# A change to a kernel

A Trainium2 kernel in raw Bass. Each change is traced through the code before it is run; then its result is given, and at the end why.

## The inputs

From the reference program:

~~~python
kernel_name = 'mk_gnn_resnorm_d1_gnn_r64_1f30db'
_drawn_inputs = setup_inputs
def setup_inputs(seed: int=0):
    np.random.seed(seed)
    _w = jnp.asarray
    def _rec_inputs():
        import jax
        import jax.numpy as jnp
        _gk = jax.random.key(seed)
        x = -0.0002117 + 1 * jax.random.normal(jax.random.fold_in(_gk, 1), (100000, 256), jnp.float32)
        src = jax.random.randint(jax.random.fold_in(_gk, 2), (25000,), 0, 100000, jnp.int32)
        dst = jnp.minimum((100000 * jax.random.uniform(jax.random.fold_in(_gk, 3), (25000,)) ** 2.0).astype(jnp.int32), 99999)
        _o = jnp.argsort(dst, stable=True)
        src = src[_o]
        dst = dst[_o]
        edge_weight = 3.40706e-05 + 0.0312496 * jax.random.normal(jax.random.fold_in(_gk, 12), (25000,), jnp.float32)
        return (x, src, dst, edge_weight)
    x, src, dst, edge_weight = _rec_inputs()
    def _L0_gnn_setup():
        import jax, jax.numpy as jnp
        import numpy as np
        N = 100000
        E = 50000
        C_IN = 256
        C_OUT = 256
        CONV_ORDER = 3
        key = jax.random.key(seed)
        k1, k2, k3, k4, k5 = jax.random.split(key, 5)
        x = jax.random.normal(k1, (N, C_IN), dtype=jnp.float32)
        edge_row = jax.random.randint(k2, (E,), 0, N, dtype=jnp.int32)
        edge_col = jax.random.randint(k3, (E,), 0, N, dtype=jnp.int32)
        edge_val = jax.random.normal(k4, (E,), dtype=jnp.float32) * (1.0 / 32.0)
        fan_in, fan_out = (C_IN, C_OUT)
        bound = 1.414 * np.sqrt(6.0 / (fan_in + fan_out))
        weight = jax.random.uniform(k5, (C_IN, C_OUT, 1 + CONV_ORDER), dtype=jnp.float32, minval=-bound, maxval=bound)
        return {'x': x, 'edge_row': edge_row, 'edge_col': edge_col, 'edge_val': edge_val, 'weight': weight}
    _L0_gnn_all = _L0_gnn_setup()
    _L0_gnn_in = {k: v for k, v in _L0_gnn_all.items() if k in ('weight',)}
    del _L0_gnn_all
    return {'x': x, 'src': src, 'dst': dst, 'edge_weight': edge_weight, 'L0_gnn_weight': _L0_gnn_in['weight']}
def setup_inputs(seed=0):
    import zlib
    import numpy as np
    out = dict(_drawn_inputs(seed))
    spreads = {}
    factors = {'edge_weight': 4.415}
    for name, (base, spread) in spreads.items():
        noise = np.random.default_rng([zlib.crc32(name.encode()), seed]).standard_normal(out[name].shape)
        drawn = base * np.exp(spread * noise) if base else spread * noise
        out[name] = jnp.asarray(drawn.astype(out[name].dtype))
    for name, factor in factors.items():
        out[name] = (out[name] * factor).astype(out[name].dtype)
    return out
~~~

## The kernel

This version passes the check below. Parts that the changes do not touch are left out, as marked.

~~~python
from contextlib import ExitStack
import concourse.bass as bass
from concourse import mybir
P = 128
F32 = mybir.dt.float32
F16 = mybir.dt.float16
BF16 = mybir.dt.bfloat16
I32 = mybir.dt.int32
ALU = mybir.AluOpType
ACT = mybir.ActivationFunctionType
EPS = 1e-5
UNROLL = 4
NOWHERE = 1 << 20
def step_done(eng, sems, it, j, back=0, by=1):
    times = it + (j - back) // len(sems) + 1
    if isinstance(times, int) and times <= 0:
        return
    eng.wait_ge(sems[(j - back) % len(sems)], times * by)
def gnn_program(nc, x, row, col, value, weight, out):
    N, C = x.shape
    E = row.shape[0]
    CO = weight.shape[1]
    HOPS = weight.shape[2] - 1
    KC = C // P
    TILES = -(-E // (P * UNROLL)) * UNROLL
    E_PAD = TILES * P
    STEPS = 2 * TILES
    ITS = STEPS // UNROLL
    PH = TILES // UNROLL
    ROWS = 2 * P
    DENSE = N // ROWS
    TAIL = N - DENSE * ROWS
    TAIL_P = TAIL // 2
    META = TILES + UNROLL
    NT = -(-N // P)
    EROWS = TILES // 2
    LO = 256
    HI = N // LO + 2
# ... lines 39 to 47 stand in the diff
    place_of = nc.dram_tensor("place_of", (NT * P, 1), I32, kind="Internal").ap()
    h2_cols = nc.dram_tensor("h2_cols", (E_PAD, C), F32, kind="Internal").ap()
    by_lo = nc.dram_tensor("by_lo", (E_PAD, REC), I32, kind="Internal").ap()
    by_row = nc.dram_tensor("by_row", (E_PAD, REC), I32, kind="Internal").ap()
    row_line = nc.dram_tensor("row_line", (E_PAD,), F32, kind="Internal").ap()
    with ExitStack() as ctx:
        def sb(name, shape, dt=F32):
            return ctx.enter_context(nc.sbuf_tensor(name, shape, dt))
        def sem(name):
            return ctx.enter_context(nc.semaphore(name))
        def sems(name, n=UNROLL):
            return [sem(f"{name}{i}") for i in range(n)]
        ident = sb("ident", [P, P])
        w_raw = sb("w_raw", [P, KC, CO * (HOPS + 1)])
        w_sb = sb("w_sb", [P, HOPS + 1, KC, CO])
        eps = sb("eps", [P, 1])
# ... lines 64 to 95 stand in the diff
        a_idx = sb("a_idx", [P, UNROLL, 3], I32)
        q_src = sb("q_src", [P, UNROLL], I32)
        q_got = sb("q_got", [P, UNROLL], I32)
# ... lines 99 to 110 stand in the diff
        mv = sb("mv", [P, 2, 2, 2])
        std = sb("std", [P, 2, 2])
        rstd = sb("rstd", [P, 2, 2])
# ... lines 114 to 120 left out
        ps_x = [ctx.enter_context(nc.psum_tensor(f"ps_x{i}", [P, 4, P], F32)) for i in range(2)]
        ps_y = [ctx.enter_context(nc.psum_tensor(f"ps_y{i}", [P, 2, CO], F32)) for i in range(2)]
        ps_h = [ctx.enter_context(nc.psum_tensor(f"ps_h{i}", [P, 4, P], F32)) for i in range(2)]
        ps_r = [ctx.enter_context(nc.psum_tensor(f"ps_r{i}", [P, 4, P], F32)) for i in range(2)]
        pads_set = sem("pads_set")
        edges_in = sem("edges_in")
        w_in = sem("w_in")
# ... lines 128 to 140 stand in the diff
        line_out = sem("line_out")
        table_out = sem("table_out")
        shifted = sem("shifted")
# ... lines 144 to 147 left out
        meta_ready = sem("meta_ready")
# ... lines 149 to 160 left out
        stats_ready = sems("stats_ready", 2)
# ... lines 162 to 184 left out
        def dense_nodes(d):
            return P if not isinstance(d, int) or d < DENSE else TAIL_P if d == DENSE else 0
# ... lines 187 to 192 left out
        def _(sp):
            sp.wait_ge(pads_set, 1)
            full = E // TILES
            for tile, a in ((row_in, row), (col_in, col), (val_in, value)):
                sp.dma_start(tile[0:full, :], a[0:full * TILES].rearrange("(p t) -> p t", t=TILES)
                             ).then_inc(edges_in, 16)
                sp.dma_start(tile[full:full + 1, 0:E - full * TILES],
                             a[full * TILES:E].rearrange("(o n) -> o n", o=1)).then_inc(edges_in, 16)
# ... lines 201 to 203 left out
            sp.dma_start(place_of.rearrange("(p t) o -> p (t o)", p=P), nowhere[:]).then_inc(table_out, 16)
            def dense(dit, jd):
                d = dit * 2 + jd
                fixed = isinstance(d, int)
                slot = (jd + 1) % 2
                if (not fixed or d + 1 <= DENSE) and not (fixed and d == 0):
                    step_done(sp, x_turned, dit, jd, 1)
                    if fixed and d + 1 == DENSE:
                        sp.dma_start(x_in[0:TAIL_P, slot], tail_of(x)).then_inc(x_landed[slot], 16)
                    else:
                        sp.dma_start(x_in[:, slot], dense_rows(x, d + 1)).then_inc(x_landed[slot], 16)
                if not fixed or d > 0:
                    step_done(sp, y_ready, dit, jd, 1)
                    if fixed and d - 1 == DENSE:
                        sp.dma_start(tail_of(out), y_out[0:TAIL_P, slot]).then_inc(y_stored[slot], 16)
                    else:
# ... lines 220 to 234 stand in the diff
            sp.dma_start(next_r[0:EROWS - 1], by_row[1:1 + (EROWS - 1) * 2 * P, :].rearrange(
                "(r n) w -> r n w", n=2 * P)).then_inc(records_in, 16)
            sp.dma_start(next_r[EROWS - 1:EROWS, 0:2 * P - 1], by_row[1 + (EROWS - 1) * 2 * P:E_PAD, :].rearrange(
                "(o n) w -> o n w", o=1)).then_inc(records_in, 16)
# ... lines 239 to 254 stand in the diff
                slot = (j - 1) % UNROLL
                if hop:
                    step_done(sp, h_row_ready, it, j, 1)
                    if hop == 1:
                        sp.dma_start(h1_rows[bass.ds((t - 1) * P, P), :], h_row[:, slot]).then_inc(h_stored[slot], 16)
                    else:
                        at = (t - 1 - TILES) * P
                        sp.dma_start(h2_rows[bass.ds(at, P), :], h_row[:, slot]).then_inc(h_stored[slot], 16)
                        sp.dma_start(h2_cols[bass.ds(at, P), :], hT[:, slot].rearrange("p k n -> p (k n)")
                                     ).then_inc(hT_stored[slot], 16)
            for j in range(UNROLL):
# ... lines 266 to 272 stand in the diff
                for j in range(UNROLL):
                    step(it, j, 1)
            for j in range(UNROLL):
# ... lines 276 to 287 stand in the diff
            sp.dma_start(h2_cols[E_PAD - P:E_PAD, :], hT[:, last].rearrange("p k n -> p (k n)")
                         ).then_inc(hT_stored[last], 16)
            for j in range(UNROLL):
                sp.wait_ge(h_stored[j], 16 * ITS)
                sp.wait_ge(hT_stored[j], 16 * PH)
            for jd in range(2):
                sp.wait_ge(x_turned[jd], (DENSE - jd) // 2 + 1)
                sp.wait_ge(y_summed[jd], (DENSE - jd) // 2 + 1)
            def load_h(i, slot):
                sp.dma_start(h1_in[:, slot], h1_rows[bass.ds(i * P, P), :]).then_inc(c_h_landed[slot], 16)
# ... lines 298 to 312 left out
            for j in range(UNROLL):
                sp.wait_ge(c_stored[j], 16 * PH)
        @block.gpsimd
        def _(pool):
            nc.gpsimd.memset(ident[:], 0.0)
            nc.gpsimd.memset(ones[:], 1.0).then_inc(consts_set, 1)
            nc.gpsimd.iota(counter_i[:], pattern=[[1, HI]], base=0, channel_multiplier=0).then_inc(counter_set, 1)
# ... lines 320 to 328 left out
            def go():
                pool.sem_inc(pool_goes, 1)
            def gather(dst_ap, rows, idx, limit, landed):
                nc.gpsimd.indirect_dma_start(
                    dst_ap, None, rows[:, :], bass.IndirectOffsetOnAxis(ap=idx, axis=0),
                    bounds_check=limit, oob_is_err=False).then_inc(landed, 16)
            def scatter(rows, idx, limit, src_ap, landed):
                nc.gpsimd.indirect_dma_start(
# ... lines 337 to 344 stand in the diff
                    for j in range(UNROLL):
                        sort(it, j, rows)
            pool.wait_ge(table_out, 16)
            def hop1(it, j):
                step_done(pool, h_summed, it, j, UNROLL)
                step_done(pool, staged, it, j)
                go()
# ... lines 352 to 358 left out
            for j in range(UNROLL):
                pool.wait_ge(t_landed[j], 16 * PH)
# ... lines 361 to 366 left out
            for j in range(UNROLL):
                pool.wait_ge(h_stored[j], 16 * PH)
# ... lines 369 to 382 left out
            for j in range(2):
                pool.wait_ge(y_stored[j], 16 * ((DENSE - j) // 2 + 1))
# ... lines 385 to 407 left out
        def _(pe):
            pe.wait_ge(setup_done, 2)
            pe.wait_ge(consts_set, 3)
            def turn_x(dit, jd):
                n = dense_nodes(dit * 2 + jd)
                if not n:
                    return
                step_done(pe, x_landed, dit, jd, by=16)
                step_done(pe, xT_ready, dit, jd, 2)
                for r in range(2):
                    for k in range(KC):
                        last = nc.tensor.transpose(ps_x[jd][:, 2 * r + k, 0:n],
                                                   x_in[0:n, jd, r, k * P:(k + 1) * P], ident[0:n, 0:n])
                last.then_inc(x_turned[jd], 1)
            def sum_y(dit, jd):
                n = dense_nodes(dit * 2 + jd)
                if not n:
                    return
                step_done(pe, xT_ready, dit, jd)
                step_done(pe, y_ready, dit, jd, 2)
                for r in range(2):
                    for k in range(KC):
                        last = nc.tensor.matmul(ps_y[jd][0:n, r], xT[:, jd, r, k, 0:n],
                                                w_sb[:, 0, k], start=(k == 0), stop=(k == KC - 1))
                last.then_inc(y_summed[jd], 1)
            def dense(dit):
                for jd in range(2):
                    sum_y(dit, jd)
# ... lines 436 to 461 stand in the diff
                for n, a in enumerate((col_r, tidx_r, row_r, val_r)):
                    last = nc.tensor.transpose(ps_r[half][:, n, 0:EROWS], a[:, half * P:(half + 1) * P],
                                               ident[0:EROWS, 0:EROWS])
            last.then_inc(meta_turned, 1)
            pe.wait_ge(meta_ready, 1)
            def turn_h(it, j):
# ... lines 468 to 470 left out
                for k in range(KC):
                    last = nc.tensor.transpose(ps_r[b][:, k], hT[:, (j - 1) % UNROLL, k], ident[:])
                last.then_inc(h_turned[(j - 1) % UNROLL], 1)
            def sum_h(it, j):
                step_done(pe, g_landed, it, j, by=16)
                step_done(pe, s_built, it, j)
                step_done(pe, hT_ready, it, j, 2)
                for k in range(KC):
# ... lines 479 to 501 stand in the diff
            step_done(pe, y_ready, DITS - 2, 1)
            for j in (UNROLL - 2, UNROLL - 1):
                step_done(pe, h_row_ready, ITS - 1, j)
            def turn_all(it, j):
                step_done(pe, c_x_landed, it - ITS, j, by=16)
                step_done(pe, c_h_landed, it - ITS, j, by=2 * 16)
                step_done(pe, h_row_ready, it, j, 2)
                for k in range(KC):
                    cols = slice(k * P, (k + 1) * P)
                    nc.tensor.transpose(ps_x[j % 2][:, k], x_dst[:, j, cols], ident[:])
                    last = nc.tensor.transpose(ps_x[j % 2][:, KC + k], h1_in[:, j, cols], ident[:])
                last.then_inc(h_turned[j], 1)
            def sum_all(it, j):
# ... lines 515 to 520 left out
                for n, lhsT in enumerate(operands):
                    last = nc.tensor.matmul(ps_y[b][:, 0], lhsT, w_sb[:, n // KC, n % KC],
                                            start=(n == 0), stop=(n == len(operands) - 1))
                last.then_inc(c_y_summed[slot], 1)
# ... lines 525 to 536 left out
        def _(act):
# ... lines 538 to 551 left out
            def norm(dit, jd):
# ... lines 553 to 557 left out
                for r in range(2):
                    last = nc.scalar.activation(y_out[0:n, jd, r], ps_y[jd][0:n, r], ACT.Identity,
                                                bias=nmr[0:n, jd, r:r + 1], scale=rstd[0:n, jd, r:r + 1])
                last.then_inc(y_ready[jd], 1)
            def dense(dit):
                for jd in range(2):
                    put_xT(dit + (jd + 1) // 2, (jd + 1) % 2)
                    deviation(dit, jd)
                    norm(dit, jd)
# ... lines 567 to 574 stand in the diff
                step_done(act, h_stored, it, j, 1 + UNROLL, by=16)
# ... lines 576 to 582 stand in the diff
                    deviation(dit, jd)
                else:
                    put_xT(dit + (jd + 1) // 2, (jd + 1) % 2)
                    put_h_row(it, j)
# ... lines 587 to 598 stand in the diff
                step_done(act, c_y_summed, it - ITS, j, UNROLL)
                nc.scalar.activation(cT[:, j], ps_x[j % 2][:], ACT.Copy).then_inc(h_row_ready[j], 1)
# ... lines 601 to 609 left out
            for jd in range(2):
                act.wait_ge(y_stored[jd], 16 * ((DENSE - jd) // 2 + 1))
# ... lines 612 to 621 left out
        def _(dve):
            nc.vector.memset(row_in[:], PAD_ROW)
            nc.vector.memset(col_in[:], 0)
            nc.vector.memset(val_in[:], 0.0)
            nc.vector.memset(nowhere[:], NOWHERE).then_inc(pads_set, 1)
# ... lines 627 to 632 stand in the diff
            dve.wait_ge(counter_set, 1)
            nc.vector.tensor_copy(counter[:], counter_i[:])
            nc.vector.tensor_copy(counter_h[:], counter_i[:]).then_inc(counter_set, 1)
            dve.wait_ge(edges_in, 6 * 16)
            dve.wait_ge(meta_cleared, 1)
            nc.vector.tensor_copy(rec[:, :, 0], row_in[:])
            nc.vector.tensor_copy(rec[:, :, 1], col_in[:])
            nc.vector.tensor_copy(rec[:, :, 2].bitcast(F32), val_in[:]).then_inc(digits_set, 1)
# ... lines 641 to 646 left out
            for k in range(KC):
                block_k = w_sb[:, 0, k, k * P:(k + 1) * P]
                last = nc.vector.tensor_tensor(block_k, block_k, ident[:], ALU.add)
            last.then_inc(setup_done, 1)
            dve.wait_ge(counter_set, 2)
            dve.wait_ge(digits_set, 1)
            def digits(n):
                if n == 0:
                    nc.vector.tensor_scalar(digit_i[:], rec[:, :, 0], LO - 1, None, ALU.bitwise_and
                                            ).then_inc(digits_set, 1)
                else:
# ... lines 658 to 673 stand in the diff
                total = ps_h[1].rearrange("p k n -> p (k n)")[:, 0:width]
                lower = ps_r[1].rearrange("p k n -> p (k n)")[:, 0:width]
                nc.vector.tensor_tensor_scan(upto[:, 0:width], ones_w[:, 0:width], total, 0.0,
                                             ALU.mult, ALU.add).then_inc(upto_set, 1)
                dve.wait_ge(upto_set, 3 * n + 1)
                nc.vector.tensor_tensor(upto[:, 0:width], upto[:, 0:width], total, ALU.subtract).then_inc(upto_set, 1)
# ... lines 680 to 699 stand in the diff
                    return
                step_done(dve, y_summed, dit, jd)
# ... lines 702 to 708 stand in the diff
                    return
# ... lines 710 to 749 stand in the diff
            nc.vector.tensor_copy(row_r[:], rec_r[:, :, 0]).then_inc(cols_f, 1)
            nc.vector.tensor_copy(col_r[:], rec_r[:, :, 1])
            nc.vector.tensor_copy(val_r[:], rec_r[:, :, 2].bitcast(F32))
            nc.vector.tensor_tensor(last_r[:], rec_r[:, :, 0], next_r[:, :, 0], ALU.not_equal).then_inc(shifted, 1)
            dve.wait_ge(shifted, 1)
            nc.vector.scalar_tensor_tensor(tidx_r[:], row_r[:], float(-NOWHERE), last_r[:],
                                           ALU.add, ALU.mult).then_inc(shifted, 1)
            dve.wait_ge(shifted, 2)
            nc.vector.tensor_scalar(tidx_r[:], tidx_r[:], float(NOWHERE), None, ALU.add).then_inc(cols_f, 1)
# ... lines 759 to 761 left out
            for half in range(2):
# ... lines 763 to 766 left out
                last = nc.vector.tensor_copy(v_col[:, tiles], ps_r[half][:, 3, 0:EROWS])
            last.then_inc(meta_ready, 1)
            dve.wait_ge(meta_ready, 1)
            def stage(it, j):
                step_done(dve, g_landed, it, j, UNROLL, by=16)
                step_done(dve, t_landed, it, j, UNROLL, by=16)
                nc.vector.tensor_copy(a_idx[:, j], meta[:, bass.ds(it * UNROLL + j, 1), 0:3].rearrange(
                    "p o n -> p (o n)")).then_inc(staged[j], 1)
            def ask_later(i, j):
                nc.vector.tensor_copy(q_src[:, j:j + 1], meta[:, bass.ds(i, 1), 0]).then_inc(q_used[j], 1)
            def use_place(it, j):
                i = it * UNROLL + (j - TILES)
                step_done(dve, q_landed, it - PH, j, by=16)
                nc.vector.scalar_tensor_tensor(v_col[:, bass.ds(i + TILES, 1)], q_got[:, j:j + 1], float(E_PAD),
                                               v_col[:, bass.ds(i, 1)], ALU.is_lt, ALU.mult)
                nc.vector.tensor_copy(h_idx[:, j:j + 1], q_got[:, j:j + 1])
                nc.vector.tensor_copy(meta[:, bass.ds(i, 1), 3], q_got[:, j:j + 1])
                ask_later(i + UNROLL, j)
            def build(it, j, hop):
                i = it * UNROLL + (j - (hop - 1) * TILES)
                if hop == 1:
                    step_done(dve, row_landed, it, j // 2, by=16)
                if hop == 2:
                    step_done(dve, q_used, it - PH + 1, j)
                nc.vector.tensor_scalar(S[:, j], row_b[:, bass.ds(i * P + 1, P)], r_col[:, bass.ds(i, 1)],
                                        v_col[:, bass.ds(i + (TILES if hop > 1 else 0), 1)],
                                        ALU.is_equal, ALU.mult)
                nc.vector.tensor_scalar(same[:, j], row_b[:, bass.ds(i * P + 1, P)], row_b[:, bass.ds(i * P, 1)],
                                        None, ALU.is_equal).then_inc(s_built[j], 1)
            def carry(it, j):
# ... lines 797 to 799 left out
                for k in range(KC):
                    last = nc.vector.scalar_tensor_tensor(
                        hT[:, j, k], same[:, j], hT[:, (j - 1) % UNROLL, k, P - 1:P], ps_h[j % 2][:, k],
                        ALU.mult, ALU.add)
# ... lines 804 to 852 stand in the diff
                nc.vector.tensor_copy(c_idx[:, j], meta[:, bass.ds(it * UNROLL + (j - STEPS), 1), 1:4].rearrange(
                    "p o n -> p (o n)")).then_inc(c_staged[j], 1)
            def c_measure(it, j):
# ... lines 856 to 858 left out
                step_done(dve, c_stored, it - ITS, j, 1 + UNROLL, by=16)
# ... lines 860 to 862 left out
            def c_factors(it, j):
# ... lines 864 to 867 left out
                nc.vector.scalar_tensor_tensor(nmr[:, b, 0:1], mv[:, b, 0, 0:1], -1.0, rstd[:, b, 0:1],
                                               ALU.mult, ALU.mult).then_inc(c_nmr_ready[slot], 1)
# ... lines 870 to 878 left out
            for j in range(UNROLL):
                dve.wait_ge(q_used[j], PH + 1)
                dve.wait_ge(hT_stored[j], 16 * PH)
# ... lines 882 to 894 left out
def kernel(**inputs):
# ... lines 896 to 905 left out
    shape = inputs['x'].shape
# ... lines 907 to 910 left out
~~~

## The check

Each version is built for the chip and then run in the instruction-level simulator with its race detector on. The run must end, and the outputs must be finite and agree with the reference within bounds. A version can fail by a data race, a semaphore race, a deadlock, NaN or inf, wrong values, a read of memory that it has not written, or a refusal by the build. The simulator fills memory that was never written with NaN and refuses most reads of bytes that still belong to an earlier tile.

## Change 1, to the kernel above

~~~diff
--- before.py
+++ after.py
@@ -39,9 +39,11 @@
     PAD_ROW = (HI - 1) * LO
     REC = 4
     FITS = ITS + PH
-    DITS = 2 * ITS
+    KITS = (PH - 1) // 2
+    SDITS = 2 * (KITS + PH)
+    DITS = SDITS + PH + 1
     assert C == 2 * P and CO == 2 * P and HOPS == 3 and TILES % UNROLL == 0
-    assert 2 * (DITS - 1) <= DENSE < 2 * DITS - 1 and TAIL % 2 == 0 and 0 < TAIL_P <= P
+    assert PH % 2 == 1 and DENSE == 2 * (DITS - 1) and TAIL % 2 == 0 and 0 < TAIL_P <= P
     assert N <= PAD_ROW < NOWHERE and LO <= 512 and HI <= 512
     h1_rows = nc.dram_tensor("h1_rows", (E_PAD, C), F32, kind="Internal").ap()
     h2_rows = nc.dram_tensor("h2_rows", (E_PAD, C), F32, kind="Internal").ap()
@@ -64,32 +66,44 @@
         ident_b = sb("ident_b", [P, P], BF16)
         ones = sb("ones", [P, P])
         below = sb("below", [P, P])
-        counter_i = sb("counter_i", [P, HI], I32)
-        counter = sb("counter", [P, HI])
-        counter_h = sb("counter_h", [P, HI], F16)
-        row_in = sb("row_in", [P, TILES], I32)
-        col_in = sb("col_in", [P, TILES], I32)
-        val_in = sb("val_in", [P, TILES])
-        rec = sb("rec", [P, TILES, REC], I32)
-        digit_i = sb("digit_i", [P, TILES], I32)
-        digit = sb("digit", [P, TILES])
-        hot = sb("hot", [P, UNROLL, HI], BF16)
-        counts = sb("counts", [P, HI])
-        upto = sb("upto", [P, HI])
-        ones_w = sb("ones_w", [P, HI])
-        place = sb("place", [P, HI])
-        picked = sb("picked", [P, HI])
+        row_b = sb("row_b", [P, 1 + E_PAD])
+        taken = [1 + E_PAD]
+        def early(shape, dt=F32):
+            each = 4 // mybir.dt.size(dt)
+            n = shape[1] * (shape[2] if len(shape) > 2 else 1)
+            taken[0] -= -(-n // each)
+            a = row_b[0:shape[0], taken[0]:taken[0] + -(-n // each)]
+            if dt != F32:
+                a = a.bitcast(dt)
+            return a.rearrange("p (a b) -> p a b", b=shape[2]) if len(shape) > 2 else a
+        counter_i = early([P, HI], I32)
+        counter = early([P, HI])
+        counter_h = early([P, HI], F16)
+        row_in = early([P, TILES], I32)
+        col_in = early([P, TILES], I32)
+        val_in = early([P, TILES])
+        rec = early([P, TILES, REC], I32)
+        digit_i = early([P, TILES], I32)
+        digit = early([P, 2 * TILES])
+        hot = early([P, 2 * UNROLL, HI], BF16)
+        counts = early([P, HI])
+        upto = early([P, HI])
+        ones_w = early([P, HI])
+        place = early([P, HI])
+        picked = early([P, HI])
+        matched = early([P, TILES])
+        rec_r = early([EROWS, 2 * P, REC], I32)
+        next_r = early([EROWS, 2 * P, REC], I32)
+        val_r = early([EROWS, 2 * P])
+        col_r = early([EROWS, 2 * P])
+        row_r = early([EROWS, 2 * P])
+        last_r = early([EROWS, 2 * P])
+        tidx_r = early([EROWS, 2 * P])
+        nowhere = early([P, NT], I32)
         place_f = sb("place_f", [P, UNROLL])
+        rank_f = sb("rank_f", [P, UNROLL])
         rec_idx = sb("rec_idx", [P, UNROLL], I32)
         rec_out = sb("rec_out", [P, UNROLL, REC], I32)
-        rec_r = sb("rec_r", [EROWS, 2 * P, REC], I32)
-        next_r = sb("next_r", [EROWS, 2 * P, REC], I32)
-        val_r = sb("val_r", [EROWS, 2 * P])
-        col_r = sb("col_r", [EROWS, 2 * P])
-        row_r = sb("row_r", [EROWS, 2 * P])
-        last_r = sb("last_r", [EROWS, 2 * P])
-        tidx_r = sb("tidx_r", [EROWS, 2 * P])
-        nowhere = sb("nowhere", [P, NT], I32)
         meta = sb("meta", [P, META, 4], I32)
         r_col = sb("r_col", [P, TILES])
         v_col = sb("v_col", [P, STEPS])
@@ -99,12 +113,12 @@
         h_idx = sb("h_idx", [P, UNROLL], I32)
         c_idx = sb("c_idx", [P, UNROLL, 3], I32)
         o_idx = sb("o_idx", [P, UNROLL], I32)
-        row_b = sb("row_b", [P, 1 + E_PAD])
         gath = sb("gath", [P, UNROLL, C])
         S = sb("S", [P, UNROLL, P])
         same = sb("same", [P, UNROLL, P])
         hT = sb("hT", [P, UNROLL, KC, P])
         h_row = sb("h_row", [P, UNROLL, C])
+        wait_pad = sb("wait_pad", [P, 1])
         x_in = sb("x_in", [P, 2, 2, C])
         xT = sb("xT", [P, 2, 2, KC, P])
         stats = sb("stats", [P, 2, 2, 6])
@@ -128,13 +142,13 @@
         consts_set = sem("consts_set")
         counter_set = sem("counter_set")
         digits_set = sem("digits_set")
-        hot_built = sems("hot_built")
-        hot_used = sems("hot_used")
+        hot_built = sems("hot_built", 2)
+        hot_used = sems("hot_used", 2)
         counts_read = sem("counts_read")
         based = sem("based")
         upto_set = sem("upto_set")
-        place_moved = sems("place_moved")
-        rec_staged = sems("rec_staged")
+        places_picked = sems("places_picked", 2)
+        rec_staged = sems("rec_staged", 2)
         rec_landed = sems("rec_landed")
         records_in = sem("records_in")
         cols_f = sem("cols_f")
@@ -220,15 +234,15 @@
                         sp.dma_start(dense_rows(out, d - 1), y_out[:, slot]).then_inc(y_stored[slot], 16)
             dense(0, 0)
             dense(0, 1)
-            with sp.Fori(1, PH) as it:
-                dense(it, 0)
-                dense(it, 1)
+            with sp.Fori(1, KITS + PH - 1) as dit:
+                dense(dit, 0)
+                dense(dit, 1)
             for j in range(UNROLL):
                 sp.wait_ge(rec_landed[j], 16 * PH)
             sp.dma_start(rec[:], by_lo.rearrange("(p t) w -> p t w", t=TILES)).then_inc(records_in, 16)
-            with sp.Fori(PH, ITS) as it:
-                dense(it, 0)
-                dense(it, 1)
+            with sp.Fori(KITS + PH - 1, SDITS) as dit:
+                dense(dit, 0)
+                dense(dit, 1)
             for j in range(UNROLL):
                 sp.wait_ge(rec_landed[j], 16 * ITS)
             sp.dma_start(rec_r[:], by_row.rearrange("(r n) w -> r n w", n=2 * P)).then_inc(records_in, 16)
@@ -239,16 +253,18 @@
             sp.wait_ge(cols_f, 1)
             sp.dma_start(row_line.rearrange("(r n) -> r n", n=2 * P), row_r[:]).then_inc(line_out, 16)
             sp.wait_ge(line_out, 16)
+            sp.wait_ge(meta_ready, 1)
             def load_rows(pair, half):
                 sp.dma_start(row_b[:, bass.ds(1 + pair * 2 * P, 2 * P)],
                              row_line[bass.ds(pair * 2 * P, 2 * P)].rearrange("(o n) -> o n", o=1).broadcast_to((P, 2 * P))
                              ).then_inc(row_landed[half], 16)
             load_rows(0, 0)
             load_rows(1, 1)
-            def step(it, j, hop, rows_too=True):
+            def step(it, j, hop, rows_too=True, with_dense=True):
                 t = it * UNROLL + j
                 if j % 2 == 0:
-                    dense(it + ITS, j // 2)
+                    if with_dense:
+                        dense(it + SDITS, j // 2)
                     if hop == 1 and rows_too:
                         step_done(sp, row_landed, it, j // 2, by=16)
                         load_rows(it * 2 + j // 2 + 2, j // 2)
@@ -266,7 +282,7 @@
                 if j:
                     step(0, j, 1)
                 else:
-                    dense(ITS, 0)
+                    dense(SDITS, 0)
                     step_done(sp, row_landed, 0, 0, by=16)
                     load_rows(2, 0)
             with sp.Fori(1, PH - 1) as it:
@@ -276,12 +292,9 @@
                 step(PH - 1, j, 1, False)
             for j in range(UNROLL):
                 step(PH, j, 2 if j else 1, False)
-            with sp.Fori(PH + 1, ITS - 2) as it:
-                for j in range(UNROLL):
-                    step(it, j, 2)
-            for it in (ITS - 2, ITS - 1):
-                for j in range(UNROLL):
-                    step(it, j, 2)
+            with sp.Fori(PH + 1, ITS) as it:
+                for j in range(UNROLL):
+                    step(it, j, 2, with_dense=False)
             last = UNROLL - 1
             step_done(sp, h_row_ready, ITS - 1, last)
             sp.dma_start(h2_rows[E_PAD - P:E_PAD, :], h_row[:, last]).then_inc(h_stored[last], 16)
@@ -337,8 +350,9 @@
                     rows[:, :], bass.IndirectOffsetOnAxis(ap=idx, axis=0), src_ap, None,
                     bounds_check=limit, oob_is_err=False).then_inc(landed, 16)
             def sort(it, j, rows):
-                step_done(pool, rec_staged, it, j)
-                go()
+                if j % 2 == 0:
+                    pool.wait_ge(rec_staged[j // 2], it + 1)
+                    go()
                 scatter(rows, rec_idx[:, j:j + 1], limit_places, rec_out[:, j], rec_landed[j])
             for first, rows in ((0, by_lo), (PH, by_row)):
                 with pool.Fori(first, first + PH) as it:
@@ -436,26 +450,36 @@
                     turn_x(dit + (jd + 1) // 2, (jd + 1) % 2)
             def wide(bank, width):
                 return bank.rearrange("p k n -> p (k n)")[:, 0:width]
-            def count(it, j, width, first):
-                step_done(pe, hot_built, it, j)
-                nc.tensor.matmul(wide(ps_h[0], width), ident_b[:], hot[:, j, 0:width],
-                                 start=first and j == 0, stop=True, skip_group_check=True
-                                 ).then_inc(hot_used[j], 1)
+            def count(half, times, width, first=False):
+                pe.wait_ge(hot_built[half], times)
+                for j in range(UNROLL):
+                    last = nc.tensor.matmul(wide(ps_h[0], width), ident_b[:], hot[:, half * UNROLL + j, 0:width],
+                                            start=first and j == 0, stop=True, skip_group_check=True)
+                last.then_inc(hot_used[half], 1)
             for n, width in ((0, LO), (1, HI)):
-                for j in range(UNROLL):
-                    count(n * PH, j, width, True)
-                with pe.Fori(n * PH + 1, (n + 1) * PH) as it:
-                    for j in range(UNROLL):
-                        count(it, j, width, False)
+                count(0, n * (KITS + 1) + 1, width, first=True)
+                if n == 0:
+                    turn_x(0, 0)
+                    count(1, 1, width)
+                    sum_y(0, 0)
+                    turn_x(0, 1)
+                    count(0, 2, width)
+                    sum_y(0, 1)
+                    turn_x(1, 0)
+                with pe.Fori(n == 0, KITS) as g:
+                    dit = g + n * (KITS + PH)
+                    count(1, g + n * KITS + 1, width)
+                    sum_y(dit, 0)
+                    turn_x(dit, 1)
+                    count(0, g + n * (KITS + 1) + 2, width)
+                    sum_y(dit, 1)
+                    turn_x(dit + 1, 0)
                 pe.wait_ge(counts_read, n + 1)
                 nc.tensor.matmul(wide(ps_h[1], width), ones[:], counts[:, 0:width], start=True, stop=True)
                 nc.tensor.matmul(wide(ps_r[1], width), below[:], counts[:, 0:width],
                                  start=True, stop=True).then_inc(based, 1)
-                if n == 0:
-                    turn_x(0, 0)
-                    dense(0)
-                with pe.Fori(n * PH + (n == 0), (n + 1) * PH) as it:
-                    dense(it)
+                with pe.Fori(n * (KITS + PH) + KITS, (n + 1) * (KITS + PH)) as dit:
+                    dense(dit)
             pe.wait_ge(cols_f, 2)
             pe.wait_ge(upto_set, 6)
             for half in range(2):
@@ -479,23 +503,27 @@
                     last = nc.tensor.matmul(ps_h[j % 2][:, k], gath[:, j, k * P:(k + 1) * P], S[:, j],
                                             start=True, stop=True)
                 last.then_inc(h_summed[j], 1)
-            def step(it, j, behind=True):
-                dit, jd = it + ITS, j // 2
-                if j % 2 == 0:
-                    sum_y(dit, jd)
-                else:
-                    turn_x(dit + (jd + 1) // 2, (jd + 1) % 2)
+            def step(it, j, behind=True, with_dense=True):
+                dit, jd = it + SDITS, j // 2
+                if with_dense:
+                    if j % 2 == 0:
+                        sum_y(dit, jd)
+                    else:
+                        turn_x(dit + (jd + 1) // 2, (jd + 1) % 2)
                 if behind:
                     turn_h(it, j)
                 sum_h(it, j)
             for j in range(UNROLL):
                 step(0, j, j > 0)
-            with pe.Fori(1, ITS - 2) as it:
+            with pe.Fori(1, PH - 1) as it:
                 for j in range(UNROLL):
                     step(it, j)
-            for it in (ITS - 2, ITS - 1):
+            for it in (PH - 1, PH):
                 for j in range(UNROLL):
                     step(it, j)
+            with pe.Fori(PH + 1, ITS) as it:
+                for j in range(UNROLL):
+                    step(it, j, with_dense=False)
             turn_h(ITS, 0)
             step_done(pe, xT_ready, DITS - 1, 0)
             step_done(pe, y_ready, DITS - 1, 0)
@@ -567,8 +595,8 @@
             act.wait_ge(setup_done, 2)
             put_xT(0, 0)
             dense(0)
-            with act.Fori(1, ITS) as it:
-                dense(it)
+            with act.Fori(1, SDITS) as dit:
+                dense(dit)
             def put_h_row(it, j):
                 slot = (j - 1) % UNROLL
                 step_done(act, h_turned, it, j, 1)
@@ -576,7 +604,7 @@
                 nc.scalar.activation(h_row[:, slot], ps_r[(j - 1) % 2][:, 0:KC].rearrange("p k n -> p (k n)"),
                                      ACT.Copy).then_inc(h_row_ready[slot], 1)
             def step(it, j, behind=True):
-                dit, jd = it + ITS, j // 2
+                dit, jd = it + SDITS, j // 2
                 if j % 2 == 0:
                     if behind:
                         put_h_row(it, j)
@@ -587,12 +615,15 @@
                     norm(dit, jd)
             for j in range(UNROLL):
                 step(0, j, j > 0)
-            with act.Fori(1, ITS - 2) as it:
+            with act.Fori(1, PH - 1) as it:
                 for j in range(UNROLL):
                     step(it, j)
-            for it in (ITS - 2, ITS - 1):
+            for it in (PH - 1, PH):
                 for j in range(UNROLL):
                     step(it, j)
+            with act.Fori(PH + 1, ITS) as it:
+                for j in range(UNROLL):
+                    put_h_row(it, j)
             put_h_row(ITS, 0)
             def put_cT(it, j):
                 step_done(act, h_turned, it, j)
@@ -627,6 +658,7 @@
             nc.vector.memset(eps[:], EPS)
             nc.vector.memset(ones_w[:], 1.0)
             nc.vector.memset(row_b[:, 0:1], -2.0)
+            nc.vector.memset(digit[:, 0:TILES], -1.0)
             nc.vector.memset(rec[:], 0)
             nc.vector.memset(next_r[:], PAD_ROW)
             nc.vector.memset(meta[:], 0).then_inc(meta_cleared, 1)
@@ -658,16 +690,17 @@
                     nc.vector.tensor_scalar(digit_i[:], rec[:, :, 0], LO.bit_length() - 1, None,
                                             ALU.logical_shift_right).then_inc(digits_set, 1)
                 dve.wait_ge(digits_set, 2 * n + 2)
-                nc.vector.tensor_copy(digit[:], digit_i[:]).then_inc(digits_set, 1)
+                nc.vector.tensor_copy(digit[:, TILES:2 * TILES], digit_i[:]).then_inc(digits_set, 1)
                 dve.wait_ge(digits_set, 2 * n + 3)
-            def one_hot(it, n, j, width):
-                step_done(dve, hot_used, it, j, UNROLL)
-                nc.vector.tensor_scalar(hot[:, j, 0:width], counter_h[:, 0:width],
-                                        digit[:, bass.ds(it * UNROLL + (j - n * TILES), 1)], None,
-                                        ALU.is_equal).then_inc(hot_built[j], 1)
+            def one_hots(group, n, half, width):
+                for j in range(UNROLL):
+                    last = nc.vector.tensor_scalar(hot[:, half * UNROLL + j, 0:width], counter_h[:, 0:width],
+                                                   digit[:, bass.ds(group * UNROLL + (j + TILES), 1)], None,
+                                                   ALU.is_equal)
+                last.then_inc(hot_built[half], 1)
             def first_places(n, width):
-                for j in range(UNROLL):
-                    dve.wait_ge(hot_used[j], (n + 1) * PH)
+                dve.wait_ge(hot_used[0], (n + 1) * (KITS + 1))
+                dve.wait_ge(hot_used[1], (n + 1) * KITS)
                 nc.vector.tensor_copy(counts[:, 0:width], ps_h[0].rearrange("p k n -> p (k n)")[:, 0:width]
                                       ).then_inc(counts_read, 1)
                 dve.wait_ge(based, n + 1)
@@ -680,20 +713,6 @@
                 dve.wait_ge(upto_set, 3 * n + 2)
                 nc.vector.tensor_tensor(place[:, 0:width], upto[:, 0:width], lower, ALU.add).then_inc(upto_set, 1)
                 dve.wait_ge(upto_set, 3 * n + 3)
-            def sort(it, n, j, width):
-                t = it * UNROLL + (j - n * TILES)
-                d_t = digit[:, bass.ds(t, 1)]
-                step_done(dve, rec_landed, it, j, UNROLL, by=16)
-                step_done(dve, place_moved, it, j, 1)
-                nc.vector.scalar_tensor_tensor(picked[:, 0:width], counter[:, 0:width], d_t, place[:, 0:width],
-                                               ALU.is_equal, ALU.mult, accum_out=place_f[:, j:j + 1])
-                nc.vector.scalar_tensor_tensor(place[:, 0:width], counter[:, 0:width], d_t, place[:, 0:width],
-                                               ALU.is_equal, ALU.add).then_inc(place_moved[j], 1)
-                nc.vector.tensor_scalar(rec_out[:, j], rec[:, bass.ds(t, 1)].rearrange("p o w -> p (o w)"),
-                                        0, None, ALU.bitwise_or)
-            def hand_over(it, j):
-                step_done(dve, place_moved, it, j)
-                nc.vector.tensor_copy(rec_idx[:, j:j + 1], place_f[:, j:j + 1]).then_inc(rec_staged[j], 1)
             def measure(dit, jd):
                 n = dense_nodes(dit * 2 + jd)
                 if not n:
@@ -702,7 +721,6 @@
                 for r in range(2):
                     last = nc.vector.bn_stats(stats[0:n, jd, r], ps_y[jd][0:n, r])
                 last.then_inc(stats_ready[jd], 1)
-                step_done(dve, stats_ready, dit, jd)
             def mean_variance(dit, jd):
                 n = dense_nodes(dit * 2 + jd)
                 if not n:
@@ -710,40 +728,80 @@
                 for r in range(2):
                     last = nc.vector.bn_aggr(mv[0:n, jd, r], stats[0:n, jd, r])
                 last.then_inc(mv_ready[jd], 1)
+            def stats_done(dit, jd):
+                if dense_nodes(dit * 2 + jd):
+                    step_done(dve, stats_ready, dit, jd)
             def factors(dit, jd):
                 n = dense_nodes(dit * 2 + jd)
                 if not n:
                     return
                 step_done(dve, std_ready, dit, jd)
                 nc.vector.reciprocal(rstd[0:n, jd], std[0:n, jd]).then_inc(rstd_ready[jd], 1)
+            def mean_factor(dit, jd):
+                n = dense_nodes(dit * 2 + jd)
+                if not n:
+                    return
                 step_done(dve, rstd_ready, dit, jd)
                 nc.vector.scalar_tensor_tensor(nmr[0:n, jd], mv[0:n, jd, :, 0], -1.0, rstd[0:n, jd],
                                                ALU.mult, ALU.mult).then_inc(nmr_ready[jd], 1)
-            def sort_four(it, n, width):
-                for j in range(UNROLL):
-                    sort(it, n, j, width)
-                    if j % 2 == 0:
-                        measure(it, j // 2)
-                    hand_over(it, j)
-                    if j % 2 == 0:
-                        mean_variance(it, j // 2)
-                    else:
-                        factors(it, j // 2)
+            def sort_pair(it, n, half, width, dit):
+                t0 = it * UNROLL + (2 * half - n * TILES)
+                slots = slice(2 * half, 2 * half + 2)
+                measure(dit, half)
+                for u in range(2):
+                    nc.vector.tensor_scalar(matched[:], digit[:, bass.ds(t0 + u, TILES)],
+                                            digit[:, bass.ds(t0 + (u + TILES), 1)], None,
+                                            ALU.is_equal, ALU.add,
+                                            accum_out=rank_f[:, 2 * half + u:2 * half + u + 1])
+                for j in range(2 * half, 2 * half + 2):
+                    step_done(dve, rec_landed, it, j, UNROLL, by=16)
+                stats_done(dit, half)
+                nc.vector.tensor_scalar(rec_out[:, slots].rearrange("p t w -> p (t w)"),
+                                        rec[:, bass.ds(t0, 2)].rearrange("p t w -> p (t w)"),
+                                        0, None, ALU.bitwise_or)
+                mean_variance(dit, half)
+                for u in range(2):
+                    last = nc.vector.scalar_tensor_tensor(
+                        picked[:, 0:width], counter[:, 0:width], digit[:, bass.ds(t0 + (u + TILES), 1)],
+                        place[:, 0:width], ALU.is_equal, ALU.mult,
+                        accum_out=place_f[:, 2 * half + u:2 * half + u + 1])
+                last.then_inc(places_picked[half], 1)
+                factors(dit, half)
+                dve.wait_ge(places_picked[half], it + 1)
+                nc.vector.tensor_tensor(rec_idx[:, slots], place_f[:, slots], rank_f[:, slots], ALU.add
+                                        ).then_inc(rec_staged[half], 1)
+                mean_factor(dit, half)
+            def count_eight(g, n, width, more=True):
+                dit = g + n * (KITS + PH)
+                for half in range(2):
+                    measure(dit, half)
+                    if half == 0:
+                        dve.wait_ge(hot_used[0], g + n * (KITS + 1) + 1)
+                        one_hots(g * 2 + 2, n, 0, width)
+                    elif more:
+                        dve.wait_ge(hot_used[1], g + n * KITS + 1)
+                        one_hots(g * 2 + 3, n, 1, width)
+                    stats_done(dit, half)
+                    nc.vector.memset(wait_pad[:], 0.0)
+                    mean_variance(dit, half)
+                    factors(dit, half)
+                    mean_factor(dit, half)
             for n, width in ((0, LO), (1, HI)):
                 if n:
                     dve.wait_ge(records_in, 16)
                 digits(n)
-                if n == 0:
-                    for j in range(UNROLL):
-                        one_hot(0, n, j, width)
-                with dve.Fori(n * PH + (n == 0), (n + 1) * PH) as it:
-                    for j in range(UNROLL):
-                        one_hot(it, n, j, width)
+                if n:
+                    dve.wait_ge(hot_used[0], KITS + 1)
+                    dve.wait_ge(hot_used[1], KITS)
+                for half in range(2):
+                    one_hots(half, n, half, width)
+                with dve.Fori(0, KITS - 1) as g:
+                    count_eight(g, n, width)
+                count_eight(KITS - 1, n, width, False)
                 first_places(n, width)
-                if n == 0:
-                    sort_four(0, n, width)
-                with dve.Fori(n * PH + (n == 0), (n + 1) * PH) as it:
-                    sort_four(it, n, width)
+                with dve.Fori(n * PH, (n + 1) * PH) as it:
+                    for half in range(2):
+                        sort_pair(it, n, half, width, it + (n + 1) * KITS)
             nc.vector.memset(hT[:], 0.0)
             nc.vector.memset(x_dst[:], 0.0).then_inc(meta_cleared, 1)
             dve.wait_ge(records_in, 4 * 16)
@@ -804,49 +862,53 @@
                 last.then_inc(hT_ready[j], 1)
             def next_of(it, j, ahead):
                 return it + (j + ahead) // UNROLL, (j + ahead) % UNROLL
-            def step(it, j, hop, stages=True, builds=True):
-                dit, jd = it + ITS, j // 2
-                if hop == 1:
-                    stage(*next_of(it, j, 3))
-                    if builds:
-                        build(*next_of(it, j, 1), 1)
-                else:
-                    if stages:
-                        use_place(*next_of(it, j, 3))
-                    if builds:
-                        build(*next_of(it, j, 1), 2)
-                if j % 2 == 0:
-                    measure(dit, jd)
+            def step(it, j, hop, stages=True, builds=True, with_dense=True):
+                dit, jd = it + SDITS, j // 2
                 step_done(dve, h_turned, it, j, UNROLL)
                 if hop == 2 and not (isinstance(it, int) and it == PH):
                     step_done(dve, hT_stored, it - PH, j, UNROLL, by=16)
                 carry(it, j)
-                if j % 2 == 0:
-                    mean_variance(dit, jd)
-                else:
+                if with_dense and j % 2 == 0:
+                    measure(dit, jd)
+                if hop == 1:
+                    stage(*next_of(it, j, 3))
+                elif stages:
+                    use_place(*next_of(it, j, 3))
+                if with_dense and j % 2 == 1:
                     factors(dit, jd)
+                if builds:
+                    build(*next_of(it, j, 2), hop)
+                if with_dense:
+                    if j % 2 == 0:
+                        stats_done(dit, jd)
+                        nc.vector.memset(wait_pad[:], 0.0)
+                        mean_variance(dit, jd)
+                    else:
+                        mean_factor(dit, jd)
             for j in range(UNROLL - 1):
                 stage(0, j)
-            build(0, 0, 1)
+            for j in range(2):
+                build(0, j, 1)
             for j in range(UNROLL):
                 step(0, j, 1)
             with dve.Fori(1, PH - 1) as it:
                 for j in range(UNROLL):
                     step(it, j, 1)
             for j in range(UNROLL):
-                step(PH - 1, j, 1, builds=j < UNROLL - 1)
+                step(PH - 1, j, 1, builds=j < UNROLL - 2)
             for j in range(UNROLL):
                 ask_later(j, j)
             for j in range(UNROLL - 1):
                 use_place(PH, j)
-            build(PH, 0, 2)
+            for j in range(2):
+                build(PH, j, 2)
             for j in range(UNROLL):
                 step(PH, j, 2)
             with dve.Fori(PH + 1, ITS - 1) as it:
                 for j in range(UNROLL):
-                    step(it, j, 2)
-            for j in range(UNROLL):
-                step(ITS - 1, j, 2, j == 0, j < UNROLL - 1)
+                    step(it, j, 2, with_dense=False)
+            for j in range(UNROLL):
+                step(ITS - 1, j, 2, j == 0, j < UNROLL - 2, with_dense=False)
             def c_stage(it, j):
                 step_done(dve, c_x_landed, it - ITS, j, UNROLL, by=16)
                 step_done(dve, g_landed, it, j, UNROLL, by=16)
~~~

### Trace

1. Hunks in order.
- Constants: KITS and SDITS are new, DITS is redefined, and an assert changes.
- Buffers: the sort buffers become views carved from the tail of `row_b`. `digit` doubles, `hot` has 8 slots, and `matched`, `rank_f` and `wait_pad` are new.
- Semaphores: `hot_built`, `hot_used`, `places_picked` and `rec_staged` become pairs, and `place_moved` goes.
- SP: the bounds of the dense loops move, there is a `meta_ready` wait before `load_rows`, and no dense work after `it = PH`.
- Pool: one wait and one `go()` per pair of scatters.
- PE: `count` takes four tiles and dense work is interleaved with it. The hop steps are split into with and without dense.
- ACT: the same split.
- DVE: ranks come from a window compare, with `sort_pair`, `count_eight`, and builds two steps ahead.

2. Constants. E = 25000 gives TILES = 49*4 = 196, E_PAD = 25088, PH = 49, ITS = 98. N = 100000 gives DENSE = 390, TAIL = 160, TAIL_P = 80, NT = 782, HI = 392, and TILES gives EROWS = 98. KITS = 24, SDITS = 2*(24+49) = 146, DITS = 146+50 = 196. The assert wants 390 == 2*195 and PH odd: both hold.

3. Views in `row_b`, in floats: the counters 980, inputs 588, rec 784, digit_i 196, digit 392, hot 8*392/2 = 1568, five width-392 buffers 1960, matched 196, rec_r and next_r 2048, five row buffers 1280, nowhere 782. The sum is 10774, so the views occupy columns 14315 to 25088. Does a row load overwrite live data? `load_rows` starts after `sp.wait_ge(meta_ready, 1)`, which DVE raises after its last copy from the turned records. `row_r` going to DRAM is closed by `sp.wait_ge(line_out, 16)`. `nowhere` is read by a DMA whose completion Pool awaits with `pool.wait_ge(table_out, 16)`. Pair 55, the first to reach column 14315, is issued at it = 26, behind `h_row_ready` of steps that needed Pool's gathers. Ordered. Column 0, set to -2.0, lies outside the views.

4. Ranks. Column TILES+t holds tile t, and columns 0..195 hold -1.0. For t = 0 the window is columns 0..195, all -1, so rank 0. For t = 100 it is columns 100..295, which is 96 pads and tiles 0..99. For t = 195 it ends at column 390, tile 194. The count of earlier equal digits in the partition replaces the increment of `place`. `rank_f` and `place_f` are read after `dve.wait_ge(places_picked[half], it + 1)`, and the rank instructions precede the one that increments. The accumulator form with `None` and `ALU.add` depends on the builder, and no printed line contradicts it.

5. Count. Groups per pass: 49. DVE builds 0 and 1, then 2g+2 and 2g+3, the last being 2*23+2 = 48 with `more=False` dropping 49. `hot_built[0]` reaches 25 and `hot_built[1]` 24. PE in pass 0 waits for 1 on half 0, 1 on half 1, 2 on half 0, and at g = 23 for 24 on half 1 and 25 on half 0. `first_places` waits 25 and 24. In pass 1, g = 0, PE waits 25 on half 1 and 27 on half 0, where group 2 is the 27th. These agree.

6. Dense indices. PE pass 0: dit 0 peeled, 1..23 in the count loop, then `Fori(24, 73)`, so 24..72. DVE pass 0: `count_eight` 0..23, then `sort_pair(..., it + (n + 1) * KITS)` with it = 0..48, so 24..72. Pass 1: PE 73..96 and 97..145; DVE g+73 and it+48 = 97..145. ACT runs 0..145. The three agree.

7. SP dense indices. The first loop is `Fori(1, KITS + PH - 1)` = `Fori(1, 72)`, so dit 1..71, since the upper end is exclusive (the old pair `Fori(1, PH)`, `Fori(PH, ITS)` shows it). SP then waits `rec_landed[j] >= 16*49` for every j before running `Fori(72, 146)`. The total is complete, but is the split one trip early? `dense(dit, jd)` loads node block d+1 with d = 2*dit+jd. The last call before the wait is d = 143, loading d = 144 into slot 0. Block 145 is loaded by `dense(72, 0)`, after the wait. The prologue loads are in left-out lines, but `x_in` has two slots and the rotation only fills slot 1 with 145 once 143 has been turned, so nothing earlier can supply it.

8. Who needs block 145 before the sort's last scatter? DVE at it = 48, half = 1 has dit = 72 and opens with `measure(dit, half)`, which does `step_done(dve, y_summed, 72, 1)`: `y_summed[1] >= 73`. PE raises the 73rd in `sum_y(72, 1)`, reached after `turn_x(72, 1)`, which waits `x_landed[1] >= 16*73`. Slot 1 has blocks 1, 3, ..., 143 landed: 72 of them, 1152 against 1168. PE stops there.

9. The ring closes. DVE increments `rec_staged[1]` for the 49th time only later in that same `sort_pair`. Pool at it = 48, j = 2 waits `rec_staged[1] >= 49`, so the scatters of j = 2 and 3 are not issued and `rec_landed[2]` stays at 16*48. SP waits for 16*49 and never reaches `dense(72, 0)`. Does half 0 slip through? Block 144 is loaded, so `sort_pair(48, 0)` can finish; half 1 cannot. In the old split SP ran dense 48 first and loaded block 98, while the sort needed only 97, so the ring did not exist there.

10. The second split has no such ring: SP runs through dit 145 and loads block 292 before waiting for 16*98, while DVE needs no later block.

11. Remaining places. Pool's pair wait covers both `rec_idx` columns, written by one instruction. The reuse of `rec_out` and `rec_idx` waits `rec_landed` four back. Builds two ahead reuse an S slot last used at j-2, whose product earlier carries consumed (the wait inside `carry` is left out). The later hop phase is not reached.

12. Weighing. Steps 3 to 6 show the memory sharing and counts ordered. Steps 7 to 9 give a cycle SP → Pool → DVE → PE → SP that every schedule meets at the last half of the first sort pass. The forecast is a deadlock.

Verdict before the run: it deadlocks (chance of passing: 3 in 100).

### Result

The version failed with a data race.

~~~text
RaceCondition: Single-core race (core 0)
WRITE(row_b) without proper synchronization with prior op WRITE(row_b) which is DVE instruction #561, but this WRITE is only synchronized with DVE instructions through #558.
Prior Instruction I-1975 : DVE TensorScalarPtr out=[dt.float32@row_b_set+18425:[[25089, 128], [1, 196]], dt.float32@rank_f_set:[[4, 128], [1, 1]]] in=[dt.float32@row_b_set:R[DVE_tmp_1982][[25089, 128], [1, 196]], dt.float32@row_b_set:R[DVE_tmp_1988][[25089, 128], [1, 1]]] op0=AluOpType.is_equal reverse0=False op1=AluOpType.add reverse1=False apply_transpose=False is_tensor_scalar_addr=False is_scalar_tensor_tensor=False is_tensor_tensor_scan=False negate_second_output=False 
Current Instruction I-1990 : DVE TensorScalarPtr out=[dt.float32@row_b_set+18425:[[25089, 128], [1, 196]], dt.float32@rank_f_set+1:[[4, 128], [1, 1]]] in=[dt.float32@row_b_set:R[DVE_tmp_1995][[25089, 128], [1, 196]], dt.float32@row_b_set:R[DVE_tmp_2001][[25089, 128], [1, 1]]] op0=AluOpType.is_equal reverse0=False op1=AluOpType.add reverse1=False apply_transpose=False is_tensor_scalar_addr=False is_scalar_tensor_tensor=False is_tensor_tensor_scan=False negate_second_output=False 
~~~

## Trying a fix

The message names two rank instructions of `sort_pair`: prior `I-1975` (DVE #561) writes `rank_f` 0 and `I-1990` writes `rank_f`+1, but both write all 196 columns of `matched` at `row_b`+18425. Nothing waits between them. The sync reaches only #558, before the two `bn_stats` and #561. Change 1 introduced the shared scratch. `picked` repeats the slip: both `u` write it, while the removed `place_moved` waits used to separate its writers. Each scratch needs two slots. The `places_picked` wait of each half then separates a slot's successive uses, while extra waits would need another semaphore. Behind this race stands the deadlock of trace steps 7 to 9: `dense(72, 0)`, which loads block 145, must precede SP's `rec_landed` wait, so the split moves to `KITS + PH`.

~~~diff
--- before.py
+++ after.py
@@ -91,6 +91,6 @@
         ones_w = early([P, HI])
         place = early([P, HI])
-        picked = early([P, HI])
-        matched = early([P, TILES])
+        picked = early([P, 2 * HI])
+        matched = early([P, 2 * TILES])
         rec_r = early([EROWS, 2 * P, REC], I32)
         next_r = early([EROWS, 2 * P, REC], I32)
@@ -235,5 +235,5 @@
             dense(0, 0)
             dense(0, 1)
-            with sp.Fori(1, KITS + PH - 1) as dit:
+            with sp.Fori(1, KITS + PH) as dit:
                 dense(dit, 0)
                 dense(dit, 1)
@@ -241,5 +241,5 @@
                 sp.wait_ge(rec_landed[j], 16 * PH)
             sp.dma_start(rec[:], by_lo.rearrange("(p t) w -> p t w", t=TILES)).then_inc(records_in, 16)
-            with sp.Fori(KITS + PH - 1, SDITS) as dit:
+            with sp.Fori(KITS + PH, SDITS) as dit:
                 dense(dit, 0)
                 dense(dit, 1)
@@ -750,5 +750,6 @@
                 measure(dit, half)
                 for u in range(2):
-                    nc.vector.tensor_scalar(matched[:], digit[:, bass.ds(t0 + u, TILES)],
+                    nc.vector.tensor_scalar(matched[:, u * TILES:(u + 1) * TILES],
+                                            digit[:, bass.ds(t0 + u, TILES)],
                                             digit[:, bass.ds(t0 + (u + TILES), 1)], None,
                                             ALU.is_equal, ALU.add,
@@ -763,5 +764,6 @@
                 for u in range(2):
                     last = nc.vector.scalar_tensor_tensor(
-                        picked[:, 0:width], counter[:, 0:width], digit[:, bass.ds(t0 + (u + TILES), 1)],
+                        picked[:, u * HI:u * HI + width], counter[:, 0:width],
+                        digit[:, bass.ds(t0 + (u + TILES), 1)],
                         place[:, 0:width], ALU.is_equal, ALU.mult,
                         accum_out=place_f[:, 2 * half + u:2 * half + u + 1])
~~~

The two writers of each scratch become disjoint, and the next half reuses a slot only after its predecessor's `places_picked` wait. The views grow by 392 + 196 columns to 11362, still inside `row_b`, and all row loads stay behind `meta_ready`. SP's `dense(72, 1)` needs only block 144 finished, which `sort_pair(48, 0)` supplies, so the ring opens. The hop phase was not reached by the failing run, and waits in left-out lines remain the main risk. Chance of passing: 80 in 100.

The patched version passed the check.

The run confirms that the patched lines pass together; no hunk was tested alone, nor was the version run on a chip. The patch cures both faults: the two slots remove the overlap, and the loop bound opens the ring. It gives up only 588 more columns of `row_b` and keeps the change. The cause says that "extra waits would need another semaphore"; more increments of `places_picked[half]` with matching counts would also have served.

## Why change 1 failed

The rule comes from the message: two overlapping DVE writes need a wait or an explicit drain between them, even on one queue. Before the change `step_done(dve, place_moved, it, j, 1)` gave it for `picked`; `matched` is new and never had one.

The second fault has its own rule: work that another engine needs in order to reach an increment must be issued before the wait on what follows from that increment. The old split of the SP loop kept to it by loading one block more than the first sort pass used.

A chip would not be harmed by the race. No printed line reads `matched` or `picked`, the useful results go to separate columns of `rank_f` and `place_f`, and the order of two discarded writes does not matter. For a chip, then, the second slots only satisfy the check; the moved loop bound is the part of the patch that removes a real fault. The Trainium skill's VectorE page warns of stale same-engine reads after writes, and there is no such read here.

The trace in hindsight. Step 4 left the race out. Its sentence "the rank instructions precede the one that increments" holds, but it checked only the columns of `rank_f`. It never asked about the first output, `matched[:]`, shared by u = 0 and u = 1. The loop `for u in range(2)` with no wait inside showed it, as did `place_moved` disappearing from the diff. Step 11 did not list the waits lost with `sort`, and step 12 was false in calling the memory sharing ordered.

The numbers of steps 7 and 8 recount correctly. Step 9 is likely wrong that `sort_pair(48, 0)` can finish. ACT's `dense(72)` calls `put_xT(72, 1)`, which would use block 145, before `deviation(72, 0)`, and `factors(72, 0)` waits on `std_ready` before `rec_staged[0]` rises. The bodies of `put_xT` and `deviation` are left out, but by that order half 0 stops as well, and the ring closes one half earlier.

That deadlock is in the printed code of the failing version, but the race stopped the run at the first sort pair, before it could show. The patched version does not have it: the first loop reaches dit 72 and loads 145 and 146 before the `rec_landed` wait. The trace's main error was to forecast only the later of the two faults.

To carry over. When a change removes a wait between instructions of one engine, or gives them a new shared scratch buffer, list every output of the adjacent instructions, including the discarded elementwise output beside an `accum_out`. Two DVE instructions writing the same columns of one scratch buffer without a wait or an explicit drain between fail this race check even if nobody reads it.
